# A change to a kernel

A Trainium2 kernel in raw Bass. Each change is traced through the code before it is run; then its result is given, and at the end why.

## The inputs

The reference program's inputs, by name, type and shape:

~~~text
L0_attn_a_x: float32 [16, 512, 128]
L0_attn_a_w_in: float32 [384, 128]
L0_attn_a_b_in: float32 [384]
L0_attn_a_w_out: float32 [128, 128]
L0_attn_a_b_out: float32 [128]
L0_attn_b_Wqkv: float32 [384, 128]
L0_attn_b_Wo: float32 [128, 128]
L0_attn_b_log_xi: float32 [16]
L0_attn_b_pi_gate_logit: float32 [16]
L0_attn_b_e_gate_logit: float32 [16]
L0_ffn_gate_w: float32 [16, 128]
L0_ffn_Wg: float32 [16, 256, 128]
L0_ffn_Wu: float32 [16, 256, 128]
L0_ffn_Wd: float32 [16, 128, 256]
L0_ffn_Ws_g: float32 [256, 128]
L0_ffn_Ws_u: float32 [256, 128]
L0_ffn_Ws_d: float32 [128, 256]
~~~

## The kernel

This version passes the check below. Parts that the changes do not touch are left out, as marked.

~~~python
from contextlib import ExitStack
import math
import numpy as np
import concourse.bass as bass
from concourse import mybir
F32 = mybir.dt.float32
BF16 = mybir.dt.bfloat16
U32 = mybir.dt.uint32
I32 = mybir.dt.int32
ALU = mybir.AluOpType
ACT = mybir.ActivationFunctionType
AX = mybir.AxisListType
P = 128
B, N, D = 16, 512, 128
H, DH = 16, 8
T = N // P
E, FE, CAP = 16, 256, 64
FJ = FE // P
EPS = 1e-5
MASKED = -1.0e30
STRIDE_A, SEG_A = 4, 64
SLOT = 64
DECAY_AT, MAX_AT = 6 * DH, 6 * DH + 3
# ... lines 24 to 30 stand in the diff
        return
    eng.wait_ge(sem, value)
def need_apart(eng, sem, value, least):
    if isinstance(value, int):
        return need(eng, sem, value)
    at = eng.to_reg(value)
    eng.wait_ge(sem, least)
    eng.wait_ge(sem, at)
class Count:
    def __init__(self, sem, per_turn):
        self.sem, self.per_turn = sem, per_turn
    def turn(self, i):
        self.base, self.n = self.per_turn * i, 0
    def add(self, ins):
        ins.then_inc(self.sem, 1)
        self.n += 1
    def wait(self, eng):
        eng.wait_ge(self.sem, self.base + self.n)
    def wait_apart(self, eng):
        need_apart(eng, self.sem, self.base + self.n, self.n)
    def end(self, what):
        assert self.n == self.per_turn, (what, self.n, self.per_turn)
def live(m, count):
    return not isinstance(m, int) or 0 <= m < count
def pipeline(eng, body, count, peel, drain):
    for n in range(peel):
        body(n, n % 2, n // 2)
    with eng.Fori(peel // 2, count // 2) as j:
        body(2 * j, 0, j)
        body(2 * j + 1, 1, j)
    for n in range(count, count + drain):
        body(n, n % 2, n // 2)
def moe_block(nc, tag, src, dst, xn_dram, gate_w, w_exp, w_sh, wd_sh):
    UNITS = 2 * FJ
    ROUNDS = CAP // 8
    EARLY = 2
    AHEAD = 6
    PAIRS = B // 2
    HALF = B // 2
    xn_rows = xn_dram.rearrange("b n d -> (b n) d")
    dst_rows = dst.rearrange("b n d -> (b n) d")
    with ExitStack() as ctx:
        def sb(name, shape, dt=F32):
            return ctx.enter_context(nc.sbuf_tensor(f"{tag}_{name}", shape, dt))
        def sem(name):
            return ctx.enter_context(nc.semaphore(f"{tag}_{name}"))
        ps = ctx.enter_context(nc.psum_tensor(f"{tag}_ps", [P, 8, 512], F32))
        ident = sb("ident", [P, P])
        xr = sb("xr", [P, B * T, D])
        gw = sb("gw", [P, E])
        wsh = sb("wsh", [P, 2 * FE])
        wdsh = sb("wdsh", [P, FJ, D])
        stats = sb("stats", [P, 2, T, 6])
        mv = sb("mv", [P, 2, T, 2])
        ve = sb("ve", [P, 2, T])
        expo = sb("expo", [P, T])
        rstd = sb("rstd", [P, 2, T])
        xn = sb("xn", [P, 2, T, D])
        xn_again = sb("xn_again", [P, 2, T, D])
        xnT = sb("xnT", [P, 2, N])
        againT = sb("againT", [P, 2, N])
        gel = sb("gel", [P, 2, 512])
        up = sb("up", [P, 2, 512])
        hT = sb("hT", [P, 2, FJ, 2 * 512])
        y = sb("y", [P, 2, T, D])
        lg = sb("lg", [P, B * T, E])
        pr = sb("pr", [P, 2, T, P])
        red = sb("red", [P, B * T])
        rows = sb("rows", [P, 2, N])
        top = sb("top", [P, 2, CAP])
        pos = sb("pos", [P, 2, CAP], U32)
        topd = sb("topd", [P, 2, 2, CAP])
        posd = sb("posd", [P, 2, 2, CAP])
        roff_i = sb("roff_i", [P, 1], I32)
        roff = sb("roff", [P, 2])
        tokens = sb("tokens", [P, E * PAIRS], U32)
        weight = sb("weight", [P, E, PAIRS])
# ... lines 108 to 113 left out
        pool_setup = sem("pool_setup")
# ... lines 115 to 173 left out
        def _(sp):
# ... lines 175 to 186 left out
            def norm_step(n, s, half):
                if live(n + 2, B):
                    sp.wait_ge(x_loaded[s], 16 * (half + 1))
# ... lines 190 to 196 left out
            def expert_load(n, s, half):
# ... lines 198 to 235 left out
        def _(pool):
            nc.gpsimd.memset(ident[:], 0.0).then_inc(pool_setup, 1)
            nc.gpsimd.memset(expo[:], -0.5).then_inc(pool_setup, 1)
            nc.gpsimd.iota(roff_i[:], [[0, 1]], base=0, channel_multiplier=1).then_inc(pool_setup, 1)
            pool.wait_ge(pool_setup, 3)
            nc.gpsimd.affine_select(out=ident[:], in_=ident[:], compare_op=ALU.not_equal, fill=1.0, base=0,
                                    pattern=[[-1, P]], channel_multiplier=1).then_inc(pool_setup, 1)
            def rstd_step(n, s, half):
# ... lines 244 to 298 left out
        def _(act):
            def copy_xnT(n, s, bank):
                act.wait_ge(turned, n + 1)
                need(act, logits_done, n - 1)
                nc.scalar.activation(xnT[:, s, :], ps[:, bank, :], ACT.Copy).then_inc(xnT_ready, 1)
            def copy_logits(m, bank):
                act.wait_ge(logits_done, m + 1)
                nc.scalar.activation(lg[:, bass.ds(m * T, T), :],
                                     ps[:, bank, 0:T * E].rearrange("p (t e) -> p t e", e=E), ACT.Copy)\
                    .then_inc(logits_read, 1)
            def norm_step(n, s, half):
# ... lines 310 to 383 left out
        def _(pe):
            pe.wait_ge(pool_setup, 4)
            pe.wait_ge(consts_loaded, 48)
            def turn(n, s, bank):
                pe.wait_ge(xn_ready, n + 1)
                for t in range(T):
                    last = nc.tensor.transpose(ps[:, bank, t * P:(t + 1) * P], xn[:, s, t, :], ident[:])
                last.then_inc(turned, 1)
            def logits(m, ms, bank):
                pe.wait_ge(xnT_ready, m + 1)
                for t in range(T):
                    last = nc.tensor.matmul(ps[:, bank, t * E:(t + 1) * E], xnT[:, ms, t * P:(t + 1) * P],
                                            gw[:], start=True, stop=True)
                last.then_inc(logits_done, 1)
            def norm_step(n, s, half):
# ... lines 399 to 520 left out
        def _(dve):
# ... lines 522 to 544 left out
            def norm_step(n, s, half):
# ... lines 546 to 549 left out
            at = [0]
            def link(ins):
                ins.then_inc(router_chain, 1)
                at[0] += 1
                dve.wait_ge(router_chain, at[0])
            def softmax(g):
                part = slice(g * HALF * T, (g + 1) * HALF * T)
                dve.wait_ge(logits_read, (g + 1) * HALF)
                link(nc.vector.tensor_reduce(red[:, part], lg[:, part, :], AX.X, ALU.max))
                nc.vector.tensor_tensor(lg[:, part, :], lg[:, part, :],
                                        red[:, part].unsqueeze(2).to_broadcast([P, HALF * T, E]), ALU.subtract)\
# ... lines 561 to 564 left out
                nc.vector.tensor_tensor(
                    pr[:, g, :, :].rearrange("p t (b e) -> p b t e", e=E),
                    lg[:, part, :].rearrange("p (b t) e -> p b t e", t=T),
                    red[:, part].rearrange("p (b t) -> p b t", t=T).unsqueeze(3).to_broadcast([P, HALF, T, E]),
                    ALU.mult).then_inc(probs_ready, 1)
            def take_rows(g):
                dve.wait_ge(rows_turned, g + 1)
                link(nc.vector.tensor_copy(rows[:, g, :], ps[:, 7, :]))
            def top_round(g, r):
                at8 = slice(8 * r, 8 * r + 8)
                link(nc.vector.max(top[:, g, at8], rows[:, g, :]))
                link(nc.vector.max_index(pos[:, g, at8], top[:, g, at8], rows[:, g, :]))
                if r < ROUNDS - 1:
                    link(nc.vector.match_replace(rows[:, g, :], top[:, g, at8], rows[:, g, :], -1.0))
            def tokens_of(g):
# ... lines 580 to 585 left out
                for a in range(2):
                    rows_a = slice(a * CAP, (a + 1) * CAP)
# ... lines 588 to 607 left out
            dve.wait_ge(pool_setup, 4)
# ... lines 609 to 635 left out
            def weigh(m, ms):
                dve.wait_ge(e_down, m + 1)
                for c in range(2):
                    if not isinstance(m, int) or m >= 2:
                        dve.wait_ge(scattered[c], 16 * PAIRS // 2 * (m - 1))
                    nc.vector.tensor_tensor(
                        eo[:, ms, 4 * c:4 * c + 4, :], ps[:, 6 + c, :].rearrange("p (k d) -> p k d", d=D),
                        weight[:, bass.ds(m, 1), 4 * c:4 * c + 4].rearrange("p a k -> p (a k)")
                        .unsqueeze(2).to_broadcast([P, 4, D]), ALU.mult).then_inc(eo_ready, 1)
# ... lines 645 to 659 left out
class Step:
    def __init__(self, i, odd, now, before, filled0, read0, first_slot, least=None):
        self.i, self.odd, self.now, self.before = i, odd, now, before
# ... lines 663 to 666 left out
        self.at = {label: k for k, (label, _) in enumerate(self.uses)}
    def slot(self, label):
        return (self.first_slot + self.at[label]) % 3
    def filled(self, label):
        return self.filled0 + self.at[label] + 1
    def read(self, label):
        k = self.at[label]
# ... lines 674 to 679 left out
    def freed(self, label):
        k = self.at[label] - 3
# ... lines 682 to 686 left out
def attention_block(nc, tag, src, dst, turns, w_qkv, w_o, causal_tiles, bias=None, gates=None, keep=None):
# ... lines 688 to 692 left out
    seen = (lambda t: range(t + 1)) if whole else (lambda t: range(t, t + 1))
    askers = (lambda k: range(k, T)) if whole else (lambda k: range(k, k + 1))
    max_groups = []
    for half in range(2):
        for t in range(T):
            n_keys = P * len(seen(t))
            pitch = {128: 128, 256: 256}.get(n_keys, 512)
            heads = 1024 // pitch
            max_groups += [(t, h, heads, n_keys, pitch) for h in range(8 * half, 8 * half + 8, heads)]
# ... lines 702 to 713 left out
    NG, NM = len(exp_groups), len(max_groups)
    GS = NG // SETS
    RING = 2 * GS
    max_half, exp_half = NM // 2, NG // 2
    split_at, turn_at = (9, 14) if whole else (4, 7)
    LEAD = 3
    def events(i):
        x, m, e, f = (0 <= i + d < turns for d in (2, 1, 0, -1))
        out = []
        def add(stage, *named):
            if stage:
                out.extend(named)
        def max_group(g):
            add(m and g < NM, (f"max{g}", "dve"))
        max_group(0)
        add(x, ("stats", None))
        add(f, ("pv30", None), ("ot0", None))
        max_group(1)
        add(x, ("aggregate", None))
        add(f, ("pv31", None))
        add(e, ("r0", "act"))
        add(f, ("pv32", None))
        max_group(2)
        add(x, ("xn", None))
        add(f, ("pv33", None))
        for g in range(NG):
            add(e, (f"exp{g}", "act"))
            max_group(g + LEAD)
            add(f and g == 0, ("ot1", None))
            add(m and g == (1 if whole else 0), ("k1", "act"))
            add(m and g == (2 if whole else 0), ("q1", "dve"))
            add(e and g == (4 if whole else 1), ("r1", "act"))
            add(f and g == 1, ("sums", "dve"))
            add(x and g == 1, ("xnT", "dve"))
            add(f and g == 3, ("oT", "act"))
            add(x and g == 2, ("qkv0", "act"))
            add(x and g == 3, ("qkv1", "act"))
            add(f and g == 4, ("proj", "dve"))
            for s in range(SETS - 1):
                for k in range(T):
                    add(e and g == GS * (s + 1) + 1 + (k if whole else 0), (f"pv{s}{k}", None))
            for c in range(4):
                add(x and g == min(split_at + c, NG - 1), (f"split{c}", None))
            add(x and g == min(split_at + 4, NG - 1), ("stack", None))
            add(x and g == turn_at, ("k0", "act"))
            add(x and g == min(turn_at + 1, NG - 1), ("q0", "dve"))
        add(m, ("negative_max", None))
        return out
    loop_pairs = max(0, (turns - 4) // 2)
    def counts(i):
        uses = [r for _, r in events(i) if r]
        return {"filled": len(uses), **{r: uses.count(r) for r in ("act", "dve")}}
    def step_of(i):
        before = [counts(j) for j in range(-2, i)]
        total = {key: sum(c[key] for c in before) for key in ("filled", "act", "dve")}
        return Step(i, i % 2, events(i), events(i - 1), total["filled"], total, total["filled"] % 3)
    def step_in_loop(n, odd):
        least, full = step_of(2 + odd), counts(2)
        ahead = {key: least.read0[key] + 2 * full[key] * (n - 1) for key in full}
        assert 2 * full["filled"] % 3 == 0
        return Step(2 * n + odd, odd, least.now, least.before, ahead["filled"], ahead, least.first_slot, least)
    def run(eng, work):
        start = turns if loop_pairs == 0 else 1
        for i in range(-2, start + 1):
            work(step_of(i))
        if loop_pairs:
            with eng.Fori(1, 1 + loop_pairs) as n:
                work(step_in_loop(n, 0))
                work(step_in_loop(n, 1))
            for i in range(2 + 2 * loop_pairs, turns + 1):
                work(step_of(i))
    with ExitStack() as ctx:
        def sb(name, shape, dt=F32):
            return ctx.enter_context(nc.sbuf_tensor(f"{tag}_{name}", shape, dt))
        def sem(name):
            return ctx.enter_context(nc.semaphore(f"{tag}_{name}"))
        ps = ctx.enter_context(nc.psum_tensor(f"{tag}_ps", [P, 8, 512], F32))
# ... lines 791 to 798 stand in the diff
        stats = sb("stats", [P, T, 6])
        mv = sb("mv", [P, T, 2])
        ve = sb("ve", [P, T])
        expo = sb("expo", [P, T])
        rstd = sb("rstd", [P, T])
        xn = sb("xn", [P, T, D])
        xnT = sb("xnT", [P, T * P])
        qkv = sb("qkv", [P, 2, T, 3 * D])
        rest = sb("rest", [P, 2, T, D])
        stk = sb("stk", [P, 2, 2, T * H, SLOT], BF16)
        qT = sb("qT", [P, 2, H // 2, T * P], BF16)
        kT = sb("kT", [P, 2, H // 2, T * P], BF16)
        v1 = sb("v1", [P, T, H, WIDE])
        v1_sets = [(4 * s, (DH + 1) * (s % 3)) for s in range(SETS)]
        mx = sb("mx", [P, T * H])
        mrest = sb("mrest", [P, 2, T * H])
        pT = sb("pT", [P, RING, 1024])
        ot = sb("ot", [P, 2, T * P])
        osum = sb("osum", [P, 2, T * H // 2])
        on = sb("on", [P, T, D])
        oT = sb("oT", [P, T * P])
        y = sb("y", [P, T, D])
        consts_loaded = sem("consts_loaded")
        pool_setup = sem("pool_setup")
        x_loaded = sem("x_loaded")
        vchain = sem("vchain")
        max_chain = sem("max_chain")
        sums_chain = sem("sums_chain")
        var_ready = sem("var_ready")
        rstd_ready = sem("rstd_ready")
        xn_ready = sem("xn_ready")
        psum_filled = sem("psum_filled")
        psum_read = {"act": sem("psum_read_by_scalar"), "dve": sem("psum_read_by_vector")}
        v_copied = sem("v_copied")
        split_done = sem("split_done")
        stack_ready = {"act": sem("q_stack_ready"), "dve": sem("k_stack_ready")}
        neg_max_ready = sem("neg_max_ready")
        pv_done = sem("pv_done")
        ot_copied = sem("ot_copied")
        y_free = sem("y_free")
        kept = sem("kept") if keep else None
        y_stored = sem("y_stored")
        setup_chain, setup_act, pool_chain, rotated = (
            sem(name) if whole else None for name in ("setup_chain", "setup_act", "pool_chain", "rotated"))
        if whole:
            lin = sb("lin", [P, 3, H])
            gts = sb("gts", [P, 3, H])
            pos_i = sb("pos_i", [P, T], I32)
            posf = sb("posf", [P, T])
            freq = sb("freq", [P, DH // 2])
            th0 = sb("th0", [P, T, DH // 2])
            th = sb("th", [P, T, H, DH // 2])
            turnsf = sb("turnsf", [P, T * H * DH // 2])
            ang = sb("ang", [P, T * H * DH // 2])
            cs = sb("cs", [P, 2, T, 2, H * DH // 2])
            rot = sb("rot", [P, T, 2 * D])
            tmp = sb("tmp", [P, 4, T, D])
            dec = sb("dec", [P, T * H])
            decr = sb("decr", [P, T * H])
        else:
            brow = sb("brow", [1, 4 * D])
            ones1 = sb("ones1", [1, P])
        block = ctx.enter_context(nc.Block())
        def slot(k):
            return ps[:, 2 * k:2 * k + 2, :].rearrange("p a c -> p (a c)")
        def wait_read(eng, step, label):
            reader, count = step.read(label)
            eng.wait_ge(psum_read[reader], count)
        @block.sync
        def _(sp):
            def load(j):
                sp.dma_start(xr[:, bass.ds(j * T, T), :], src(j)).then_inc(x_loaded, 16)
            load(0)
            sp.dma_start(wqkv[:], w_qkv).then_inc(consts_loaded, 16)
            sp.dma_start(wo[:], w_o).then_inc(consts_loaded, 16)
            if whole:
                for c in range(3):
                    sp.dma_start(lin[:, c, :], gates[c].unsqueeze(0).to_broadcast([P, H]))\
                        .then_inc(consts_loaded, 16)
            else:
                sp.dma_start(brow[:], bias).then_inc(consts_loaded, 16)
            if keep:
                sp.dma_start(*keep).then_inc(kept, 16)
            sp.sem_inc(y_free, 1)
            def work(step):
                i = step.i
                for label, _ in step.now:
                    if label == "stats":
                        if not isinstance(i, int) or i > -2:
                            sp.wait_ge(x_loaded, 16 * (i + 2))
                            load(i + 2)
                    elif label == "proj":
                        wait_read(sp, step, "proj")
                        sp.dma_start(dst(i - 1), y[:, :, :]).then_inc(y_stored, 16)
                        sp.wait_ge(y_stored, 16 * i)
                        sp.sem_inc(y_free, 1)
            run(sp, work)
            if keep:
                sp.wait_ge(kept, 16)
        @block.gpsimd
        def _(pool):
            if whole:
                nc.gpsimd.iota(pos_i[:], [[P, T]], base=0, channel_multiplier=1).then_inc(pool_setup, 1)
                for f in range(DH // 2):
                    value = float(np.float32(math.pi) ** np.float32(1.0 - 2 * f / DH))
                    nc.gpsimd.memset(freq[:, f:f + 1], value).then_inc(pool_setup, 1)
            first = POSITIONS if whole else 0
            nc.gpsimd.memset(expo[:], -0.5).then_inc(pool_setup, 1)
# ... lines 907 to 928 stand in the diff
                nc.gpsimd.tensor_copy(select[:, n, :, :],
                                      ident[:].rearrange("p (j c) -> p j c", c=WIDE)[:, :, c:c + DH + 1])\
# ... lines 931 to 940 stand in the diff
                labels = [label for label, _ in step.now]
                if "aggregate" in labels:
                    pool.wait_ge(var_ready, j + 1)
                    nc.gpsimd.tensor_tensor(rstd[:], ve[:], expo[:], ALU.pow).then_inc(rstd_ready, 1)
                if "exp0" in labels:
                    if "pv33" in labels:
                        need_apart(pool, pv_done, SETS * i, SETS * step.least.i)
                    for h, c in v1_sets:
                        last = nc.gpsimd.tensor_copy(v1[:, :, h:h + 4, c:c + DH],
                                                     qkv[:, odd, :, 2 * D + h * DH:2 * D + (h + 4) * DH]
                                                     .rearrange("p t (h e) -> p t h e", e=DH))
                    last.then_inc(v_copied, 1)
                if "qkv1" in labels and whole:
                    if isinstance(i, int) and i == -2:
                        pool.wait_ge(setup_act, 3)
                    chain.turn(j)
                    wait_read(pool, step, "qkv1")
                    even, one = (qkv[:, odd, :, bass.ds(o, D, step=2)] for o in range(2))
                    cos, sin = (cs[:, c, :, :, :].rearrange("p t a x -> p t (a x)") for c in range(2))
                    for c, (a, b) in enumerate(((even, cos), (one, sin), (even, sin), (one, cos))):
                        chain.add(nc.gpsimd.tensor_tensor(tmp[:, c, :, :], a, b, ALU.mult))
                    chain.wait(pool)
                    need(pool, split_done, j)
                    nc.gpsimd.tensor_tensor(rot[:, :, bass.ds(0, D, step=2)], tmp[:, 0, :, :], tmp[:, 1, :, :],
                                            ALU.subtract)
                    nc.gpsimd.tensor_tensor(rot[:, :, bass.ds(1, D, step=2)], tmp[:, 2, :, :], tmp[:, 3, :, :],
                                            ALU.add).then_inc(rotated, 1)
                    chain.end("rotation")
            run(pool, work)
        @block.scalar
        def _(act):
            if whole:
                act.wait_ge(consts_loaded, 80)
                nc.scalar.activation(gts[:, :, :], lin[:, :, :], ACT.Exp, scale=-1.0).then_inc(setup_act, 1)
                for c in range(2):
                    act.wait_ge(setup_chain, ANGLE_STEPS[c])
                    nc.scalar.activation(cs[:, c, :, 0, :], ang[:].rearrange("p (t x) -> p t x", t=T), ACT.Sin)
                    nc.scalar.activation(cs[:, c, :, 1, :], ang[:].rearrange("p (t x) -> p t x", t=T), ACT.Sin)\
                        .then_inc(setup_act, 1)
            def work(step):
                i, odd = step.i, step.odd
                for label, reader in step.now:
                    if label == "stack":
                        act.wait_ge(split_done, i + 3)
                        for a, b in ((0, 1), (0, 2), (4, 3)):
                            last = nc.scalar.activation(stk[:, odd, 0, :, b * DH:(b + 1) * DH],
                                                        stk[:, odd, 0, :, a * DH:(a + 1) * DH], ACT.Copy)
                        last.then_inc(stack_ready["act"], 1)
                    if label[:2] == "ot":
                        b = int(label[2:])
                        act.wait_ge(pv_done, SETS * (i - 1) + BANKS[b][-1] + 1)
                        nc.scalar.activation(ot[:, b, :], ps[:, 6 + b, :], ACT.Copy).then_inc(ot_copied, 1)
                    if reader != "act":
                        continue
                    here = slot(step.slot(label))
                    act.wait_ge(psum_filled, step.filled(label))
                    if label[:3] == "exp":
                        g = int(label[3:])
                        if g % GS == 0:
                            need(act, pv_done, SETS * i + g // GS - 1)
                        nc.scalar.activation(pT[:, g % RING, :], here, ACT.Exp, scale=SCALE)\
                            .then_inc(psum_read["act"], 1)
                    elif label[:3] == "qkv":
                        c = int(label[3:])
                        if c == 0:
                            need(act, v_copied, i + 1)
                            need(act, split_done, i + 1)
                        nc.scalar.activation(qkv[:, odd, 2 * c:2 * c + 2, :],
                                             here.rearrange("p (a x) -> p a x", a=2)[:, :, 0:3 * D],
                                             ACT.Copy).then_inc(psum_read["act"], 1)
                    elif label == "oT":
                        nc.scalar.activation(oT[:], here[:, 0:T * P], ACT.Copy).then_inc(psum_read["act"], 1)
                    else:
                        out, turn = {"k0": (kT, odd), "k1": (kT, 1 - odd), "r0": (qT, odd), "r1": (qT, odd)}[label]
                        c = int(label[1])
                        nc.scalar.activation(out[:, turn, 4 * c:4 * c + 4, :],
                                             here.bitcast(BF16).rearrange("p (a x) -> p a x", a=4),
                                             ACT.Copy).then_inc(psum_read["act"], 1)
            run(act, work)
        @block.tensor
        def _(pe):
            pe.wait_ge(pool_setup, POOL_SETUP[whole])
            pe.wait_ge(consts_loaded, 80 if whole else 48)
            def side(x, turn, h, rows, c0, n):
                r0 = SLOT * (h % 2)
                return x[r0:r0 + rows, turn, h // 2, c0:c0 + n]
            def ps_strided(out, first, count, gap):
                if gap == P:
                    return out[:, first:first + count * P].rearrange("p (x k) -> p x k", k=P)
                whole_bank = out[:, first // 512 * 512:first // 512 * 512 + 512]
                at = first % 512
                if 512 % gap == 0:
                    return whole_bank.rearrange("p (x k) -> p x k", k=gap)[:, at // gap:at // gap + count, at % gap:at % gap + P]
                assert at == 0 and gap == 384 and count == 2
                return whole_bank.rearrange("p (x k) -> p x k", k=P)[:, bass.ds(0, 2, step=3), :]
            def wait_reads(step, *uses):
                for reader in psum_read:
                    found = [(use(step.least)[1], use) for use in uses
                             if use(step.least) is not None and use(step.least)[0] == reader]
                    if found:
                        count, use = max(found, key=lambda x: x[0])
                        need_apart(pe, psum_read[reader], use(step)[1], count)
            def work(step):
                i, odd, least = step.i, step.odd, step.least.i
                for label, reader in step.now:
                    if label[:2] == "pv":
                        s, k = int(label[2]), int(label[3])
                        if k == 0 and s < SETS - 1:
                            wait_reads(step, lambda x: x.read(f"exp{GS * (s + 1) - 1}"))
                        elif k == 0:
                            wait_reads(step, lambda x: x.read_before(f"exp{NG - 1}"))
                        if s == 0 and k == 0:
                            need_apart(pe, v_copied, i + 1, least + 1)
                            need_apart(pe, ot_copied, 2 * i, 2 * least)
                        b = bank_of[s]
                        for h in range(4 * s, 4 * s + 4):
                            g, col = where[h, k]
                            n_q, row = len(askers(k)) * P, WIDE * (h % 4)
                            last = nc.tensor.matmul(ps[row:row + WIDE, 6 + b, k * P:k * P + n_q],
                                                    v1[:, k, h, :], pT[:, g % RING, col:col + n_q],
                                                    start=(s == BANKS[b][0] and k == 0),
                                                    stop=(s == BANKS[b][-1] and k == T - 1),
                                                    tile_position=(0, row))
                        if k == T - 1:
                            last.then_inc(pv_done, 1)
                    if not reader:
                        continue
                    out = slot(step.slot(label))
                    needed = {"max0": [lambda x: x.read_before("k0"), lambda x: x.read_before("q0")],
                              f"max{max_half}": [lambda x: x.read("k1"), lambda x: x.read("q1")],
                              "exp0": [lambda x: x.read("r0")], f"exp{exp_half}": [lambda x: x.read("r1")],
                              "qkv0": [lambda x: x.read("xnT")], "oT": [lambda x: x.read("sums")],
                              "proj": [lambda x: x.read("oT")]}.get(label, [])
                    wait_reads(step, lambda x: x.freed(label), *needed)
                    kind, number = label.rstrip("0123456789"), int("0" + label.lstrip("abcdefghijklmnopqrstuvwxyzTN"))
                    if kind in ("k", "q", "r"):
                        turn = 1 - odd if label in ("k1", "q1") else odd
                        if label == "k0":
                            need_apart(pe, stack_ready["dve"], i + 3, least + 3)
                        if label == "q0":
                            need_apart(pe, stack_ready["act"], i + 3, least + 3)
                        if label == "r0":
                            need_apart(pe, neg_max_ready, i + 1, least + 1)
                        for pair in range(4 * number, 4 * number + 4):
                            for t in range(T):
                                at = ((pair % 4) * T + t) * P
                                last = nc.tensor.transpose(
                                    out.bitcast(BF16)[:, at:at + P],
                                    stk[:, turn, int(kind == "k"), t * H + 2 * pair:t * H + 2 * pair + 2, :]
                                    .rearrange("p a s -> p (a s)"), identb[:])
                    elif kind == "max":
                        t, h0, heads, n_keys, pitch = max_groups[number]
                        for h in range(h0, h0 + heads):
                            col = 512 * (h % 2) + pitch * ((h - h0) // 2)
                            nc.tensor.matmul(out[:, col:col + n_keys], side(qT, 1 - odd, h, ROWS1, t * P, P),
# ... lines 1096 to 1105 stand in the diff
                        for h, k, col in exp_groups[number]:
                            n_q = len(askers(k)) * P
                            nc.tensor.matmul(out[:, col:col + n_q], side(kT, odd, h, ROWS2, k * P, P),
# ... lines 1109 to 1125 stand in the diff
                        for t in range(T):
                            last = nc.tensor.transpose(out[:, t * P:(t + 1) * P], xn[:, t, :], ident[:])
                    elif kind == "qkv":
                        for a in range(2):
                            t = 2 * number + a
                            part = out[:, 512 * a:512 * a + 3 * D]
                            last = nc.tensor.matmul(part, xnT[:, t * P:(t + 1) * P], wqkv[:], start=True, stop=whole)
                            if not whole:
                                last = nc.tensor.matmul(part, ones1[:], brow[0:1, 0:3 * D], start=False, stop=True)
                    elif kind == "sums":
                        need_apart(pe, ot_copied, 2 * i, 2 * least)
                        for b, sets in enumerate(BANKS):
                            for t in range(T):
                                at = 512 * (t // 2) + ((t % 2) * H + 4 * sets[0]) * (DH + 1)
                                last = nc.tensor.matmul(out[:, at:at + 4 * len(sets) * (DH + 1)],
                                                        ot[:, b, t * P:(t + 1) * P],
                                                        select[:, 0:len(sets), :, :]
                                                        .rearrange("p s j e -> p (s j e)"), start=True, stop=True)
                    elif kind == "oT":
                        for t in range(T):
                            last = nc.tensor.transpose(out[:, t * P:(t + 1) * P], on[:, t, :], ident[:])
                    elif kind == "proj":
                        for t in range(T):
                            part = out[:, t * D:(t + 1) * D]
                            last = nc.tensor.matmul(part, oT[:, t * P:(t + 1) * P], wo[:], start=True, stop=whole)
                            if not whole:
                                last = nc.tensor.matmul(part, ones1[:], brow[0:1, 3 * D:4 * D],
                                                        start=False, stop=True)
                    last.then_inc(psum_filled, 1)
            run(pe, work)
        @block.vector
        def _(dve):
            if not whole:
                dve.wait_ge(pool_setup, POOL_SETUP[whole])
            at = [0]
            def link(ins):
                ins.then_inc(setup_chain, 1)
                at[0] += 1
                dve.wait_ge(setup_chain, at[0])
            def angles(c):
                flat = th[:, :, :, :].rearrange("p t h f -> p (t h f)")
                turn_hi = 6.28125
                turn_lo = float(np.float32(2 * math.pi - turn_hi))
                quarter = (0.25, 0.0)[c]
                link(nc.vector.tensor_scalar(turnsf[:], flat, 1.0 / (2 * math.pi), quarter, ALU.mult, ALU.add))
                link(nc.vector.tensor_scalar(turnsf[:], turnsf[:], 12582912.0, None, ALU.add))
                link(nc.vector.tensor_scalar(turnsf[:], turnsf[:], 12582912.0, None, ALU.subtract))
                if c:
                    dve.wait_ge(setup_act, 2)
                link(nc.vector.scalar_tensor_tensor(ang[:], turnsf[:], -turn_hi, flat, ALU.mult, ALU.add))
                link(nc.vector.scalar_tensor_tensor(ang[:], turnsf[:], -turn_lo, ang[:], ALU.mult, ALU.add))
                link(nc.vector.tensor_scalar(ang[:], ang[:], quarter * 2 * math.pi, None, ALU.add))
                link(nc.vector.tensor_scalar(ang[:], ang[:], 3.1415925, -3.1415925, ALU.min, ALU.max))
                assert at[0] == ANGLE_STEPS[c], at
            def setup_gates():
                dve.wait_ge(setup_act, 1)
                link(nc.vector.tensor_scalar(gts[:, 1:3, :], gts[:, 1:3, :], 1.0, None, ALU.add))
                link(nc.vector.reciprocal(gts[:, 1:3, :], gts[:, 1:3, :]))
                dve.wait_ge(pool_setup, POSITIONS)
                link(nc.vector.tensor_copy(posf[:], pos_i[:]))
                link(nc.vector.tensor_tensor(th0[:, :, :], posf[:].unsqueeze(2).to_broadcast([P, T, DH // 2]),
                                             freq[:].unsqueeze(1).to_broadcast([P, T, DH // 2]), ALU.mult))
                for t in range(T):
                    link(nc.vector.tensor_tensor(th[:, t, :, :], th0[:, t:t + 1, :].to_broadcast([P, H, DH // 2]),
                                                 gts[:, 1, :].unsqueeze(2).to_broadcast([P, H, DH // 2]), ALU.mult))
                angles(0)
            def setup_decay():
                link(nc.vector.tensor_tensor(gts[:, 0, :], gts[:, 0, :], gts[:, 2, :], ALU.mult))
                dec_v = dec[:].rearrange("p (t h) -> p t h", h=H)
                link(nc.vector.tensor_tensor(dec_v, posf[:].unsqueeze(2).to_broadcast([P, T, H]),
                                             gts[:, 0:1, :].to_broadcast([P, T, H]), ALU.mult))
                link(nc.vector.tensor_scalar(dec[:], dec[:], 1.0 / SCALE, None, ALU.mult))
                dve.wait_ge(pool_setup, POOL_SETUP[whole])
                k_dec = [[stk[:, turn, 1, :, DECAY_AT + c] for c in range(3)] for turn in range(2)]
                link(nc.vector.tensor_copy(k_dec[0][0], dec[:]))
                link(nc.vector.tensor_tensor(decr[:], dec[:], k_dec[0][0], ALU.subtract))
# ... lines 1202 to 1209 left out
            def parts_step(step, c_step):
# ... lines 1211 to 1217 left out
                if c_step == 0:
# ... lines 1219 to 1222 left out
                    if "r1" in step.at:
# ... lines 1224 to 1239 left out
            def work(step):
# ... lines 1241 to 1244 left out
                for label, reader in step.now:
# ... lines 1246 to 1250 left out
                    elif label == "aggregate":
                        need_apart(dve, vchain, chain.base + chain.n, PARTS_CHAIN * (step.least.i + 2) + chain.n)
# ... lines 1253 to 1290 left out
                    here = slot(step.slot(label))
                    dve.wait_ge(psum_filled, step.filled(label))
                    if label[:3] == "max":
                        t, h0, heads, n_keys, pitch = max_groups[int(label[3:])]
                        nc.vector.tensor_reduce(
                            mx[:, t * H + h0:t * H + h0 + heads].rearrange("p (x a) -> p a x", a=2),
                            here.rearrange("p (a x k) -> p a x k", a=2, k=pitch)[:, :, :, 0:n_keys],
                            AX.X, ALU.max).then_inc(psum_read["dve"], 1)
                    elif label == "xnT":
                        nc.vector.tensor_copy(xnT[:], here[:, 0:T * P]).then_inc(psum_read["dve"], 1)
# ... lines 1301 to 1303 left out
                    elif label in ("q0", "q1"):
                        c, turn = (0, odd) if label == "q0" else (1, 1 - odd)
                        nc.vector.tensor_copy(qT[:, turn, 4 * c:4 * c + 4, :],
                                              here.bitcast(BF16).rearrange("p (a x) -> p a x", a=4))\
                            .then_inc(psum_read["dve"], 1)
                    elif label == "sums":
                        sums = here.rearrange("p (a x) -> p a x", a=2)[:, :, 0:T // 2 * H * (DH + 1)]\
# ... lines 1311 to 1314 left out
                        nc.vector.tensor_tensor(on[:, :, :].rearrange("p (a t) (h e) -> p a (t h) e", a=2, e=DH),
                                                sums[:, :, :, 0:DH],
                                                osum[:, :, :].unsqueeze(3).to_broadcast([P, 2, T // 2 * H, DH]),
                                                ALU.mult).then_inc(psum_read["dve"], 1)
                    elif label == "proj":
                        dve.wait_ge(y_free, i)
                        nc.vector.tensor_tensor(y[:, :, :], here[:, 0:T * D].rearrange("p (t d) -> p t d", d=D),
# ... lines 1322 to 1363 left out
~~~

## The check

Each version is built for the chip and then run in the instruction-level simulator with its race detector on. The run must end, and the outputs must be finite and agree with the reference within bounds. A version can fail by a data race, a semaphore race, a deadlock, NaN or inf, wrong values, a read of memory that it has not written, or a refusal by the build. The simulator fills memory that was never written with NaN and refuses most reads of bytes that still belong to an earlier tile.

## Change 1, to the kernel above

~~~diff
--- before.py
+++ after.py
@@ -24,7 +24,7 @@
 ROWS1, ROWS2 = MAX_AT, MAX_AT + 3
 ANGLE_STEPS = (15, 22)
 POSITIONS = 1 + DH // 2
-POOL_SETUP = {True: 26, False: 24}
+POOL_SETUP = {True: 37, False: 35}
 SCALE = 1.0 / math.sqrt(DH)
 def need(eng, sem, value):
     if isinstance(value, int) and value <= 0:
@@ -791,8 +791,9 @@
         ident = sb("ident", [P, P])
         identb = sb("identb", [P, P], BF16)
         select = sb("select", [P, 3, 4, DH + 1])
-        mask_q = sb("mask_q", [P, P], BF16)
-        mask_k = sb("mask_k", [P, P], BF16)
+        identh = sb("identh", [P, 2, P], BF16)
+        mask_q = sb("mask_q", [P, 2, P], BF16)
+        mask_k = sb("mask_k", [P, 2, P], BF16)
         wqkv = sb("wqkv", [P, 3 * D])
         wo = sb("wo", [P, D])
         xr = sb("xr", [P, turns * T, D])
@@ -907,22 +908,33 @@
             nc.gpsimd.memset(ident[:], 0.0).then_inc(pool_setup, 1)
             nc.gpsimd.memset(mask_q[:], 0.0).then_inc(pool_setup, 1)
             nc.gpsimd.memset(mask_k[:], 0.0).then_inc(pool_setup, 1)
+            nc.gpsimd.memset(identh[:], 0.0).then_inc(pool_setup, 1)
             nc.gpsimd.memset(stk[:, :, :, :, DECAY_AT:SLOT].rearrange("p a b n s -> p (a b n) s"), 0.0)\
                 .then_inc(pool_setup, 1)
             nc.gpsimd.memset(v1[:], 0.0).then_inc(pool_setup, 1)
-            pool.wait_ge(pool_setup, first + 6)
+            pool.wait_ge(pool_setup, first + 7)
             nc.gpsimd.affine_select(out=ident[:], in_=ident[:], compare_op=ALU.not_equal, fill=1.0, base=0,
                                     pattern=[[-1, P]], channel_multiplier=1).then_inc(pool_setup, 1)
-            nc.gpsimd.affine_select(out=mask_q[:], in_=mask_q[:], compare_op=ALU.is_ge, fill=MASKED, base=0,
-                                    pattern=[[-1, P]], channel_multiplier=1).then_inc(pool_setup, 1)
-            nc.gpsimd.affine_select(out=mask_k[:], in_=mask_k[:], compare_op=ALU.is_ge, fill=MASKED, base=0,
-                                    pattern=[[1, P]], channel_multiplier=-1).then_inc(pool_setup, 1)
+            for rows in range(2):
+                pool.wait_ge(pool_setup, first + 8 + 6 * rows)
+                for half in range(2):
+                    here = slice(SLOT * rows, SLOT * rows + SLOT)
+                    nc.gpsimd.affine_select(out=identh[here, half, :], in_=identh[here, half, :],
+                                            compare_op=ALU.not_equal, fill=1.0, base=SLOT * half,
+                                            pattern=[[-1, P]], channel_multiplier=1).then_inc(pool_setup, 1)
+                    nc.gpsimd.affine_select(out=mask_q[here, half, :], in_=mask_q[here, half, :],
+                                            compare_op=ALU.is_ge, fill=MASKED, base=SLOT * half,
+                                            pattern=[[-1, P]], channel_multiplier=1).then_inc(pool_setup, 1)
+                    nc.gpsimd.affine_select(out=mask_k[here, half, :], in_=mask_k[here, half, :],
+                                            compare_op=ALU.is_ge, fill=MASKED, base=-SLOT * half,
+                                            pattern=[[1, P]], channel_multiplier=-1).then_inc(pool_setup, 1)
+            pool.wait_ge(pool_setup, first + 20)
             for h, c in v1_sets:
                 nc.gpsimd.memset(v1[:, :, h:h + 4, c + DH:c + DH + 1], 1.0).then_inc(pool_setup, 1)
             for turn in range(2):
                 nc.gpsimd.memset(stk[:, turn, 0, :, DECAY_AT:DECAY_AT + 3], 1.0).then_inc(pool_setup, 1)
                 nc.gpsimd.memset(stk[:, turn, 1, :, MAX_AT:MAX_AT + 3], 1.0).then_inc(pool_setup, 1)
-            pool.wait_ge(pool_setup, first + 17)
+            pool.wait_ge(pool_setup, first + 28)
             nc.gpsimd.tensor_copy(identb[:], ident[:]).then_inc(pool_setup, 1)
             for n in range(3):
                 c = (DH + 1) * n
@@ -931,10 +943,10 @@
                     .then_inc(pool_setup, 1)
             if not whole:
                 nc.gpsimd.memset(ones1[:], 1.0).then_inc(pool_setup, 1)
-                pool.wait_ge(pool_setup, 22)
-                nc.gpsimd.memset(mask_q[SEG_A:P, 0:SEG_A], MASKED).then_inc(pool_setup, 1)
-                pool.wait_ge(pool_setup, 23)
-                nc.gpsimd.memset(mask_k[0:SEG_A, SEG_A:P], MASKED).then_inc(pool_setup, 1)
+                pool.wait_ge(pool_setup, 33)
+                nc.gpsimd.memset(mask_q[:, 1, 0:SEG_A], MASKED).then_inc(pool_setup, 1)
+                pool.wait_ge(pool_setup, 34)
+                nc.gpsimd.memset(mask_k[:, 0, SEG_A:P], MASKED).then_inc(pool_setup, 1)
             chain = Count(pool_chain, 4)
             def work(step):
                 i, j, odd = step.i, step.i + 2, step.odd
@@ -1096,10 +1108,11 @@
                                              side(kT, 1 - odd, h, ROWS1, seen(t)[0] * P, n_keys),
                                              start=h < h0 + 2, stop=False, skip_group_check=True)
                         each = heads // 2
-                        for bank in range(2):
+                        for half, bank in ((0, 0), (0, 1), (1, 0), (1, 1)):
+                            rows = slice(SLOT * bank, SLOT * bank + SLOT)
                             diag = out[:, 512 * bank:512 * bank + each * pitch].rearrange("p (x k) -> p x k", k=pitch)
-                            last = nc.tensor.matmul(diag[:, :, n_keys - P:n_keys], identb[:],
-                                                    mask_q[:].unsqueeze(1).to_broadcast([P, each, P]),
+                            last = nc.tensor.matmul(diag[:, :, n_keys - P:n_keys], identh[rows, half, :],
+                                                    mask_q[rows, half, :].unsqueeze(1).to_broadcast([SLOT, each, P]),
                                                     start=False, stop=True, skip_group_check=True)
                     elif kind == "exp":
                         begun = set()
@@ -1109,17 +1122,13 @@
                                              side(qT, odd, h, ROWS2, k * P, n_q),
                                              start=h % 2 not in begun, stop=False, skip_group_check=True)
                             begun.add(h % 2)
-                        for bank in range(2):
+                        for half, bank in ((0, 0), (0, 1), (1, 0), (1, 1)):
+                            rows = slice(SLOT * bank, SLOT * bank + SLOT)
                             at = sorted(col - 512 * bank for h, _, col in exp_groups[number] if h % 2 == bank)
                             gap = at[1] - at[0] if len(at) > 1 else P
                             assert at == [at[0] + gap * x for x in range(len(at))], at
-                            first = 512 * bank + at[0]
-                            diag = out[:, first:first + gap * (len(at) - 1) + P]
-                            if len(at) > 1:
-                                diag = ps_strided(out, first, len(at), gap)
-                            last = nc.tensor.matmul(diag, identb[:],
-                                                    mask_k[:].unsqueeze(1).to_broadcast([P, len(at), P])
-                                                    if len(at) > 1 else mask_k[:],
+                            last = nc.tensor.matmul(ps_strided(out, 512 * bank + at[0], len(at), gap), identh[rows, half, :],
+                                                    mask_k[rows, half, :].unsqueeze(1).to_broadcast([SLOT, len(at), P]),
                                                     start=False, stop=True, skip_group_check=True)
                     elif kind == "xnT":
                         need_apart(pe, xn_ready, i + 3, least + 3)
~~~

### Trace

1. The hunks in order.
 - `POOL_SETUP` goes from 26/24 to 37/35.
 - `identh` `[P, 2, P]` bf16 is new; `mask_q` and `mask_k` grow from `[P, P]` to `[P, 2, P]`.
 - Pool setup: one more memset (`identh`), waits moved to `first + 7`, `first + 8 + 6 * rows`, `first + 20` and `first + 28`, and twelve `affine_select`s in place of two.
 - Non-whole tail: waits 33 and 34, and memsets on `mask_q[:, 1, 0:SEG_A]` and `mask_k[:, 0, SEG_A:P]`.
 - "max" on PE: four mask matmuls with 64 contraction rows instead of two with 128.
 - "exp" on PE: the same, and `ps_strided` is now called for every count.

2. Semaphore count, whole case (`first` = 5). The iota and four `freq` memsets give 5. Memsets of `expo`, `ident`, `mask_q`, `mask_k`, `identh`, `stk` and `v1` give 12, which is `first + 7`. The `ident` select gives 13. The loop adds 2 × 2 × 3 = 12, giving 25 = `first + 20`. The `v1_sets` memsets are four (the old total of 17 = 6 + 3 + 4 + 4 confirms it), and the four `stk` memsets lead to 33 = `first + 28`. `identb` gives 34 and three `select` copies give 37. That equals `POOL_SETUP[True]`.

3. Non-whole case (`first` = 0): 7, 8, 20, 28, then `identb` and `select` make 32 and `ones1` 33. `wait_ge(pool_setup, 33)` holds, the `mask_q` memset makes 34, the next wait is 34, and the `mask_k` memset makes 35. The constant is 35. No wait exceeds what was issued before it, so none hangs.

4. Can some other increment satisfy one of the new Pool waits? Every one equals the full number of increments issued so far, all by Pool. It can only be met when all of those have completed. At `rows = 0` the wait is `first + 8`, at `rows = 1` it is `first + 14`. No substitution is possible.

5. Pool ordering between writers. The Trainium skill's GPSIMD reference says consecutive Pool instructions are not a barrier between the cores. The first `affine_select` on `identh` comes after `first + 7` and `first + 8`, so the zero memsets are complete. Inside one `rows` trip the six selects touch three tensors and two `half` columns, all disjoint. The 1.0 memsets on `v1` and `stk` overwrite zeros that completed by `first + 7`. The late `mask_q` memset overwrites select output complete since `first + 28`. PE and the decay setup wait for the full `POOL_SETUP`.

6. Contents. For local row r of a 64-row block, the `identh` test value is 64·half + r − c, filled with 1.0 at c = r + 64·half. Are rows 64 to 127 counted from the slice start? The code uses one base for both blocks, which needs the channel index to start at the operand's first partition. The printed old uses all start at partition 0, and the Trainium skill does not say how the channel index counts. This stays a residual risk; an operand as start address plus active channel count fits the relative reading.

7. Mask algebra on that reading. The matmul gives out[m, n] = Σ identh[r, half, m] · mask[r, half, n]. Half 0 reaches m = 0..63, half 1 reaches m = 64..127. `mask_q` keeps 0 where 64·half + r − n ≥ 0, thus m ≥ n; example m = 70: half 1, r = 6, n = 70 kept, n = 71 gets −1e30. `mask_k` keeps n ≥ m. The other half adds 0 · (−1e30) = −0, finite. All bytes of the three tensors are memset first, so no NaN enters the product.

8. Segment masks. The old write hit rows 64..127, columns 0..63 of `mask_q`; the new `mask_q[:, 1, 0:64]` hits exactly the logical rows 64..127, in both copies. The old `mask_k[0:64, 64:128]` becomes `mask_k[:, 0, 64:128]`, logical rows 0..63. They agree.

9. Row tiles and PSUM. `side` places head h at partition 64·(h % 2), with 51 or 54 rows; its output bank is h % 2. The mask matmul for bank 0 reads partitions 0..63 and that for bank 1 reads 64..127. Could two row tiles write one bank together, which the Trainium skill's PSUM page reports as a collision? In bank 0 all writers use rows 0..63, in bank 1 all use 64..127. The sequence (0,0), (0,1), (1,0), (1,1) alternates bank and tile together, so never one bank from two tiles within a group. Reuse of a slot goes through `freed`, a semaphore wait on the reader. Closed.

10. Accumulation. The first head matmul of each bank has `start=True`; the bits over the bank clear, and then each head matmul sets them on the columns it writes. Masks have `start=False`, so both halves add onto set bits. Half 0 has `stop=True` and half 1 still accumulates: the PSUM page says `last_mm` behaves as 0x0, and `skip_group_check=True` stands on each of these matmuls.

11. Completion. `last` is (1,1), and it alone gets `psum_filled`. Does it cover (1,0) on the other row tile? The TensorE page states matmuls complete in program order, and that a single increment on the last tile is sound. Count per label stays one.

12. Shapes. Max, non-whole: pitch 128, `each` = 4, output `[128, 4, 128]`, 512 fp32, one bank; the moving operand broadcasts to `[64, 4, 128]`. Whole, t = 3: `n_keys` 512, `each` = 1, diag columns 384..511. Exp: count 1 gives `gap = P`, and `ps_strided` returns `[P, 1, 128]` at columns first..first+127, matching `[64, 1, 128]`. Gaps 256 and 384 go the old path. Stationary `[64, 128]` and moving start at the same partition, 0 or 64, and both are bf16.

13. Space. Growth is 512 + 256 + 256 = 1024 bytes. With 20 exp groups (`RING` 10), `WIDE` 32 and 16 turns, the whole case sums to about 203,600 bytes before and 204,624 after, against about 212,800; a margin near 8 KiB. The group list and `turns` are in omitted lines, so this is an estimate.

14. Weighing. No failing count, order, bank or shape turned up. The riskiest new access is the 64-row mask matmul accumulating into the score banks, closed by `rows = slice(SLOT * bank, SLOT * bank + SLOT)`, which pairs each bank with the tile of its heads. What remains is the channel index of selects starting at partition 64, which would surface as wrong values. The forecast is a pass.

Verdict before the run: it passes the check (chance of passing: 88 in 100).

### Result

The version passed the check. It also gave the right result on a Trainium2 chip.

## Why change 1 passed

A near version failed with a data race:

~~~text
RaceCondition: Serialization hazard (Pool instruction with Q7 core 4 reading SBUF partitions 64-79 then Pool instruction with Q7 core 0 reading SBUF partitions 64-79): the earlier instruction is Pool instruction #13 and engine Pool is only synchronized with Pool instructions through #11 when the current instruction issues; two Q7 cores both reading, or both writing, the same 16 SBUF partitions at the same time can corrupt data and hang the Pool engine (seen on trn2 hardware). Make the Pool engine wait for the earlier instruction's completion before it issues the current one.
Earlier instruction:
[cut]
~~~

From that version to this one:

~~~diff
--- before.py
+++ after.py
@@ -917,4 +917,5 @@
                                     pattern=[[-1, P]], channel_multiplier=1).then_inc(pool_setup, 1)
             for rows in range(2):
+                pool.wait_ge(pool_setup, first + 8 + 6 * rows)
                 for half in range(2):
                     here = slice(SLOT * rows, SLOT * rows + SLOT)
@@ -928,4 +929,5 @@
                                             compare_op=ALU.is_ge, fill=MASKED, base=-SLOT * half,
                                             pattern=[[1, P]], channel_multiplier=-1).then_inc(pool_setup, 1)
+            pool.wait_ge(pool_setup, first + 20)
             for h, c in v1_sets:
                 nc.gpsimd.memset(v1[:, :, h:h + 4, c + DH:c + DH + 1], 1.0).then_inc(pool_setup, 1)
~~~

The easiest place to break is Pool setup. The new selects take `here = slice(SLOT * rows, SLOT * rows + SLOT)`, so at `rows = 1` they start at partition 64. Q7 cores are counted from the operand's start partition (settled fact), so core 0 serves partitions 64-79 there. In an operand starting at 0, core 4 serves them.

The message gives the rule: two Q7 cores must not both read, or both write, the same 16 partitions at once. It names core 4, then core 0, reading 64-79. The earlier instruction is likely the `ident` select, and the later one likely the first `identh` select at `rows = 1`.

Here `pool.wait_ge(pool_setup, first + 8 + 6 * rows)` makes Pool wait for the `ident` select (increment `first + 8`) before any sliced select. `pool.wait_ge(pool_setup, first + 20)` guards the way back: the last selects have core 0 writing 64-79, then the full-partition `v1` memsets have core 4 writing them. That second pair is not run alone; the near version lacked both waits.

On PE, `rows = slice(SLOT * bank, SLOT * bank + SLOT)` gives each score bank one row tile, the tile its heads use. All twelve selects are counted in 37 and 35.

The trace in hindsight. Steps 2 and 3 recount to 37 and 35, and steps 7 to 12 hold. The forecast rests on them, but the trace missed the sharpest risk. Step 5 tested Pool ordering only through overwritten data and disjoint tensors, and never asked which Q7 core serves partitions 64-79. Step 4 took the waits as count checks, so the lines that decide the case were seen without their purpose. The pass, with the right result on the chip, settles the doubt of step 6: the channel index counts from the operand's first partition. Step 6 was a guess on that point. Step 13 rested on left-out lines for the group list and `turns`; the build confirms that the space suffices.

To carry over. When Pool instructions change from full-partition operands to slices starting at another partition, work out which Q7 core serves each 16 partitions and check for a completion wait at both the entry to and the exit from the sliced run, even where the tensors are disjoint.
